# A change to a kernel

A Trainium2 kernel in raw Bass. Each change is traced through the code before it is run; then its result is given, and at the end why.

## The inputs

From the reference program:

~~~python
kernel_name = 'mk_seq_preln_d1_jaxref_r8_4bca52'
_drawn_inputs = setup_inputs
def setup_inputs(seed: int=0):
    np.random.seed(seed)
    _w = jnp.asarray
    def _L0_attn_setup():
        import jax, jax.numpy as jnp
        import numpy as np
        ROPE_BASE = 10000.0
        def _rope_tables(T, head_dim, dtype):
            inv_freq = 1.0 / ROPE_BASE ** (jnp.arange(0, head_dim, 2, dtype=jnp.float32) / head_dim)
            freqs = jnp.arange(T, dtype=jnp.float32)[:, None] * inv_freq[None, :]
            freqs = jnp.repeat(freqs, 2, axis=-1)
            return (jnp.cos(freqs).astype(dtype), jnp.sin(freqs).astype(dtype))
        def _rotate_half(x):
            x = x.reshape(x.shape[:-1] + (-1, 2))
            x1, x2 = (x[..., 0], x[..., 1])
            return jnp.stack((-x2, x1), axis=-1).reshape(x.shape[:-2] + (-1,))
        def _apply_rope(x, cos, sin):
            return x * cos[None, None] + _rotate_half(x) * sin[None, None]
        key = jax.random.key(seed)
        k1, k2, k3 = jax.random.split(key, 3)
        B, T, C = (4, 256, 128)
        x = jax.random.normal(k1, (B, T, C), dtype=jnp.float32)
        W_attn = jax.random.normal(k2, (C, 3 * C), dtype=jnp.float32) * 0.02
        W_proj = jax.random.normal(k3, (C, C), dtype=jnp.float32) * 0.02
        return {'x': x, 'W_attn': W_attn, 'W_proj': W_proj}
    _L0_attn_in = _L0_attn_setup()
    def _L0_ffn_setup():
        import jax, jax.numpy as jnp
        import numpy as np
        from jax.scipy.special import logsumexp
        EPS = 1e-06
        SINKHORN_ITERS = 8
        TEMPERATURE = 1.0
        def sinkhorn(logits):
            t = jnp.log(jnp.clip(logits, EPS)) / TEMPERATURE
            for _ in range(SINKHORN_ITERS):
                t = t - logsumexp(t, axis=-2, keepdims=True)
                t = t - logsumexp(t, axis=-1, keepdims=True)
            return jnp.exp(t)
        key = jax.random.key(seed)
        k1, k2, k3 = jax.random.split(key, 3)
        b, n, d, e, h = (4, 512, 128, 8, 1)
        x = jax.random.normal(k1, (b, n, d), dtype=jnp.float32)
        gate_w = jax.random.normal(k2, (h, d, e), dtype=jnp.float32)
        experts = jax.random.normal(k3, (e, d, d), dtype=jnp.float32) * 0.02
        return {'x': x, 'gate_w': gate_w, 'experts': experts}
    _L0_ffn_in = _L0_ffn_setup()
    _d = {'L0_attn_x': _L0_attn_in['x'], 'L0_attn_W_attn': _L0_attn_in['W_attn'], 'L0_attn_W_proj': _L0_attn_in['W_proj'], 'L0_ffn_gate_w': _L0_ffn_in['gate_w'], 'L0_ffn_experts': _L0_ffn_in['experts']}
    _x0 = _d['L0_attn_x']
    _d['L0_attn_x'] = jax.random.normal(jax.random.fold_in(jax.random.key(seed), 1), (8, 512, 128), dtype=_x0.dtype)
    del _x0
    return _d
def setup_inputs(seed=0):
    import zlib
    import numpy as np
    out = dict(_drawn_inputs(seed))
    spreads = {}
    factors = {'L0_attn_W_attn': 5.65, 'L0_attn_W_proj': 3.685}
    for name, (base, spread) in spreads.items():
        noise = np.random.default_rng([zlib.crc32(name.encode()), seed]).standard_normal(out[name].shape)
        drawn = base * np.exp(spread * noise) if base else spread * noise
        out[name] = jnp.asarray(drawn.astype(out[name].dtype))
    for name, factor in factors.items():
        out[name] = (out[name] * factor).astype(out[name].dtype)
    return out
~~~

## The kernel

This version passes the check below. Parts that the changes do not touch are left out, as marked.

~~~python
import numpy as np
import concourse.bass as bass
from concourse import mybir
from contextlib import ExitStack
F32 = mybir.dt.float32
F16 = mybir.dt.float16
BF16 = mybir.dt.bfloat16
U32 = mybir.dt.uint32
ACT = mybir.ActivationFunctionType
ALU = mybir.AluOpType
AX = mybir.AxisListType
B, T, C = 8, 512, 128
H, HD = 16, 8
E = 8
P = 128
TB = T // P
PAIRS = H // 2
TOPK = T // E
SINKHORN_ITERS = 8
MID = B * E - 2
LN_EPS = 1e-5
CLIP_EPS = 1e-6
Q_PART = [0, 0, 0, 1, 1, 2]
K_PART = [1, 0, 2, 0, 1, 0]
SLOTS = [[slice(0, 3), slice(3, 5), slice(5, 6)], [slice(1, 6, 2), slice(0, 5, 4), slice(2, 3)]]
PRODUCTS = len(Q_PART)
HEAD_ROWS = len(Q_PART) * HD
ROWS_K = 2 * HEAD_ROWS
MAX_ROW = ROWS_K
ALL_K = MAX_ROW + 4
VS = HD + 1
VKB = H * VS + 32
STEP = [("w", 8), ("n", 0), ("n", 1), ("v", 0), ("u", 0), ("w", 9), ("x", 0), ("u", 1), ("u", 2),
        ("v", 3), ("u", 3), ("mx", 0), ("v", 1), ("v", 2), ("u", 4), ("c", 0), ("x", 1), ("u", 5),
        ("c", 1), ("u", 6), ("c", 2), ("x", 2), ("u", 7), ("c", 3), ("c", 4), ("c", 5), ("x", 3),
        ("ot", 0), ("c", 6), ("u", 8), ("c", 7), ("u", 9), ("x", 4)]
LAST_V = [i for kind, i in STEP if kind == "v"][-1]
EXTRAS = {(0, 1): "xnT n", (0, 2): "q n", (0, 3): "qs n", (0, 4): "k n", (1, 0): "ks n",
          (1, 1): "yT p", (1, 2): "proj p", (1, 3): "v n", (2, 4): "xn2T p", (3, 2): "logits p"}
ROTATE = {(0, "c", 4): 0, (1, "u", 2): 1}
CUT = {(1, "x", 0): (0, 0), (1, "v", 1): (1, 0), (1, "c", 1): (1, 1), (1, "u", 6): (0, 1),
       (1, "x", 3): (1, 2)}
CUT_V = {(1, "c", 4): (0, 2)}
PART_ORDER = [(0, 0), (1, 0), (1, 1), (0, 1), (1, 2), (0, 2)]
SUBTRACT = {(1, "u", 2): (1, 0), (1, "u", 3): (0, 0), (1, "c", 1): (0, 1), (1, "u", 6): (1, 1)}
NORMALIZE = (0, "w", 9)
STATISTICS2 = (2, "w", 9)
RSTD2_AT = (2, "w", 9)
NORMALIZE2 = (2, "u", 6)
UNITS = [[(3, i, 0)] for i in range(4)] + [[(2, i, 0), (0, i, 3 * P)] for i in range(4)] + \
        [[(1, 2 * i, 0), (1, 2 * i + 1, 2 * P)] for i in range(2)]
NU = len(UNITS)
CHUNKS = [[(i, 0, 0)] for i in range(4)] + [[(i, 1, 0), (i, 3, 3 * P)] for i in range(4)] + \
         [[(2 * i, 2, 0), (2 * i + 1, 2, 2 * P)] for i in range(2)]
NC = len(CHUNKS)
AT = {(i, kb): (c, col) for c, parts in enumerate(CHUNKS) for i, kb, col in parts}
BANK = [0, 1, 2, 0, 1, 2, 0, 1, 2, 1]
BACK = [4, 2, 4, 3, 3, 3, 3, 3, 3, 2]
NZ = 8
ZEROED = {0: 2, 1: 6, 3: 6, 2: 8}
# ... lines 61 to 71 left out
MISC = _shared_bank_order()
MISC_START = ["xnT n"]
MISC_END = ["ot3 p", "yT p", "proj p", "xn2T p", "logits p"]
PREV = sum(m.endswith("p") for m in MISC)
NEXT = sum(m.endswith("n") for m in MISC)
DIRECT = 5
STORED = DIRECT * TB
SHARE = [[3], [3], [3], [2, 3], [2, 3]]
OTHERS = [[t for t in range(TB) if t not in own] for own in SHARE]
DENSE_END, DENSE_SINK = 3, SINKHORN_ITERS
def by_now(b):
    return sum(map(len, SHARE[:b + 1])), sum(map(len, OTHERS[:b + 1]))
class Batch:
    def __init__(self, b, par, prev=True, nxt=True, order=MISC):
        self.b, self.par, self.prev, self.nxt = b, par, prev, nxt
# ... lines 87 to 96 left out
    def extra(self, s, x):
        name, _, kind = EXTRAS.get((s, x), "").partition(" ")
        return name if (kind == "n" and self.nxt) or (kind == "p" and self.prev) else None
    def misc(self, name):
        return self.base + self.order.index(name)
def build(nc, x_in, w_qkv, w_swap, w_proj, gate_w, experts, rope, tri, ident, small, out):
    ctx = ExitStack()
    with ctx:
        def sb(name, shape, dt=F32):
            return ctx.enter_context(nc.sbuf_tensor(name, shape, dt))
        def sem(name):
            return ctx.enter_context(nc.semaphore(name))
        YS = sb("YS", [P, 22 * E * C])
        taken = [0]
        def arena(shape, dt=F32, keep=P):
            n = int(np.prod(shape[1:]))
            words = n if dt == F32 else n // 2
            v = YS[:, taken[0]:taken[0] + words]
            taken[0] += words
            v = v if dt == F32 else v.bitcast(dt)
            if len(shape) == 3:
                v = v.rearrange("p (a t) -> p a t", a=shape[1])
            return v
        KZ = [[arena([P, PAIRS, T], BF16) for h in range(2)] for i in range(2)]
        QP = [arena([P, PAIRS, T], BF16) for i in range(2)]
        PT = [arena([P, NC, T]) for i in range(2)]
        assert STORED * E * C <= taken[0] <= 22 * E * C
        WQKV = sb("WQKV", [P, 3 * C])
        WSWAP = sb("WSWAP", [P, 2 * C])
        WPROJ = sb("WPROJ", [P, C])
        WGATE = sb("WGATE", [P, E])
        WEXP = sb("WEXP", [P, E, C])
        ROPE = sb("ROPE", [P, 4, T])
        TRI = sb("TRI", [P, T])
        IDF = sb("IDF", [P, P])
        IDB = sb("IDB", [P, P], BF16)
        SMALL = sb("SMALL", [P, T + 2 * B * E - 2 + E])
        RANKC = sb("RANKC", [P, 2 * B * E - 2], BF16)
        ONES = sb("ONES", [P, P])
        NHALF = sb("NHALF", [P, B * TB])
        ONER = sb("ONER", [2, PAIRS * T], BF16)
        X = sb("X", [P, B * TB, C])
        LG = sb("LG", [P, B * TB, E])
        VP = [sb(f"VP{i}", [P, TB * VKB]) for i in range(2)]
        XN = sb("XN", [P, TB, C])
        XNT = sb("XNT", [P, T])
        ST = sb("ST", [P, B * TB, 6])
        MV = sb("MV", [P, B * TB, 2])
        RSTD = sb("RSTD", [P, B * TB])
        SHIFT = sb("SHIFT", [P, B * TB])
        TC = sb("TC", [P, T])
        TS = sb("TS", [P, T])
        RES = [sb(f"RES{w}", [P, T]) for w in range(2)]
        PARTS = [sb(f"PARTS{w}", [P, 3, T], BF16) for w in range(2)]
        MX = [sb(f"MX{i}", [P, 16]) for i in range(2)]
        NMX = sb("NMX", [P, 8, 2, 2], BF16)
        JUNK = [sb(f"JUNK{i}", [P, T], BF16) for i in range(3)]
        OT = sb("OT", [P, T])
        RSUM = sb("RSUM", [P, TB, 4])
        Y = sb("Y", [P, TB, C])
        YT = sb("YT", [P, T])
# ... lines 158 to 163 left out
        KT = sb("KT", [P, B, TB, E])
        PROD = sb("PROD", [P, 2, TB, B * E // 2])
        GATES = sb("GATES", [P, TB, B, E])
        SCALED = sb("SCALED", [P, B, TB, E])
        RINV = sb("RINV", [P, B * TB])
        RSC = sb("RSC", [P, B * TB])
        CSUM = sb("CSUM", [P, B, E])
        CSC = sb("CSC", [P, B, E])
        GT = [sb(f"GT{i}", [B * E, T]) for i in range(2)]
        TOPV = [sb(f"TOPV{i}", [B * E, 8]) for i in range(2)]
        TOPI = sb("TOPI", [B * E, TOPK], U32)
        TOPF = sb("TOPF", [B * E, 2, TOPK])
        IT = sb("IT", [P, B * E // 2])
        TOKEN = sb("TOKEN", [P, T], F16)
        OH = [sb(f"OH{i}", [P, T], BF16) for i in range(4)]
        RT = sb("RT", [B * E, T])
        KEY = sb("KEY", [P, TB * B, E])
        KMAX = sb("KMAX", [P, B * TB])
        HARD = sb("HARD", [P, B * TB, E])
        OPEN = sb("OPEN", [P, TB * B, E])
        W = sb("W", [P, TB * B * E])
        XS = [sb(f"XS{i}", [P, T]) for i in range(2)]
        WY = [YS[:, E * C * n:E * C * n + E * C].rearrange("p (e c) -> p e c", e=E)
# ... lines 187 to 190 left out
        CHB = ctx.enter_context(nc.psum_tensor("CHB", [P, 3 * T], F32))
        ROWB = ctx.enter_context(nc.psum_tensor("ROWB", [P, 3 * T], F32))
        CH = [CHB[:, T * i:T * i + T] for i in range(3)]
        ROWP = [ROWB[:, T * i:T * i + T] for i in range(3)]
        PVB = ctx.enter_context(nc.psum_tensor("PVB", [P, T], F32))
        MB = ctx.enter_context(nc.psum_tensor("MB", [P, T], F32))
        MBH = MB[:, :].bitcast(BF16)
        MB4 = MB[:, :].rearrange("p (a c) -> p a c", a=TB)
        SUMS = (MB, PVB)
        FIRSTB = ROWP + CH[0:2]
        EXPB = [CHB[:, 0:2 * T], ROWB[:, 0:2 * T]]
        DIRECTB = [(CH[0], CH[1]), (ROWP[0], ROWP[1]), (CH[2], PVB[:, :]), (ROWP[2], MB[:, :])]
        xn2_dram = nc.dram_tensor("xn2_scratch", [B, P, T], F32, kind="Internal").ap()
        scratch = nc.dram_tensor("parts_scratch", [2, 2, PRODUCTS, HD, 2, PAIRS, T], BF16, kind="Internal").ap()
# ... lines 205 to 209 left out
        later_weights = sem("later_weights_loaded")
        first_full = sem("first_projections")
        built = sem("constants_built")
        first_turned = sem("first_turned")
        one_rows = sem("one_rows_loaded")
        rows_ready = sem("score_rows_ready")
        row_max = sem("row_max_done")
        nmax_high = sem("minus_max_high")
        nmax_ready = sem("minus_max_ready")
        chunk_ready = sem("score_chunk_ready")
        exp_done = sem("exp_done")
        causal_done = sem("causal_done")
        pv_done = sem("pv_done")
        pv_copied = sem("pv_copied")
        misc_full = sem("misc_full")
        misc_free = sem("misc_free")
# ... lines 226 to 263 left out
        def batches(eng, one):
            one(Batch(0, 0, prev=False))
            with eng.Fori(1, B - 2, 2) as i:
                one(Batch(i, 1))
                one(Batch(i + 1, 0))
            one(Batch(B - 1, 1, nxt=False))
        def store_part(queue, b, par, w, n):
            queue.wait_ge(part[w], 3 * b + n + 1)
            dst = scratch[w, par][SLOTS[w][n]].rearrange("s d h a t -> (d h a) s t")
            queue.dma_start(dst, PARTS[w][:, n:n + 1, :].to_broadcast([P, dst.shape[1], T])).then_inc(stored[w], 16)
        def load_rows(queue, b, par, w):
            queue.wait_ge(stored[w], 48 * b + 48)
            for h in range(2):
                rows = (QP[par] if w == 0 else KZ[par][h])[:, :, :].rearrange("p a t -> p (a t)")
                queue.dma_start(rows[HEAD_ROWS * h:HEAD_ROWS * h + HEAD_ROWS, :],
                                scratch[w, par, :, :, h].rearrange("s d a t -> (s d) (a t)")).then_inc(loaded[w], 16)
        @block.sync
        def _(sp):
            xv = x_in.rearrange("b (t p) c -> b p t c", p=P)
            Xv = [X[:, TB * b:TB * b + TB, :] for b in range(B)]
            sp.dma_start(Xv[0], xv[0]).then_inc(x_first, 16)
            sp.dma_start(IDF[:, :], ident).then_inc(ident_loaded, 16)
            sp.dma_start(WQKV[:, :], w_qkv).then_inc(weights, 16)
            sp.dma_start(WSWAP[:, :], w_swap).then_inc(weights, 16)
            sp.dma_start(ROPE[:, :, :], rope).then_inc(weights, 16)
            sp.dma_start(TRI[:, :], tri).then_inc(tables, 16)
            sp.dma_start(SMALL[:, :], small).then_inc(tables, 16)
            sp.dma_start(WPROJ[:, :], w_proj).then_inc(later_weights, 16)
            sp.dma_start(WGATE[:, :], gate_w).then_inc(later_weights, 16)
            for b in range(1, B):
                sp.dma_start(Xv[b], xv[b]).then_inc(x_rest, 16)
            sp.dma_start(WEXP[:, :, :], experts.rearrange("e d o -> d e o")).then_inc(later_weights, 16)
            sp.wait_ge(built, 8)
            for i in range(2):
                for h in range(2):
                    r = MAX_ROW + 2 * h
                    sp.dma_start(KZ[i][h][r:r + 2, :, :].rearrange("p a t -> p (a t)"),
                                 ONER[:, :]).then_inc(one_rows, 16)
            for n in range(3):
                store_part(sp, 0, 0, 0, n)
            load_rows(sp, 0, 0, 0)
            def one(bt):
                if bt.nxt:
                    for w, n in PART_ORDER:
                        store_part(sp, bt.b + 1, 1 - bt.par, w, n)
                    if bt.prev:
                        sp.wait_ge(chunk_ready, 4 * NC * bt.b)
                    load_rows(sp, bt.b + 1, 1 - bt.par, 0)
                    load_rows(sp, bt.b + 1, 1 - bt.par, 1)
                if bt.prev:
                    save_xn2(bt)
            def save_xn2(bt):
                sp.wait_ge(misc_free, bt.misc("xn2T") + 1)
                sp.dma_start(xn2_dram[bass.ds(bt.b - 1, 1), :, :].rearrange("a p t -> p (a t)"),
                             XN2S[:, :]).then_inc(xn2_saved, 16)
            batches(sp, one)
            def load_xn2(b):
                sp.dma_start(XS[b % 2][:, :], xn2_dram[b]).then_inc(xs_ready[b % 2], 16)
            sp.wait_ge(xn2_saved, 16 * (B - 1))
            load_xn2(0)
            load_xn2(1)
            save_xn2(Batch(B, 0, order=MISC_END))
            for b in range(2, B):
                sp.wait_ge(y_full, TB * (b - 1))
                if b == B - 1:
                    sp.wait_ge(xn2_saved, 16 * B)
                load_xn2(b)
            for b in list(range(DIRECT, B)) + list(range(DIRECT)):
                if b >= DIRECT:
                    sp.wait_ge(chain, TB * E * (b - DIRECT + 1))
                else:
                    own, others = by_now(b)
                    own = min(own + own % 2, by_now(DIRECT - 1)[0])
                    sp.wait_ge(chain, TB * E * (B - DIRECT) + E * own)
                    sp.wait_ge(folded, 4 * others)
                sp.dma_start(out[b].rearrange("(t p) c -> p t c", p=P), X[:, TB * b:TB * b + TB, :]).then_inc(out_saved, 16)
            sp.wait_ge(out_saved, 16 * B)
        @block.tensor
        def _(pe):
            def misc(bt, name):
                n = bt.misc(name)
                if not isinstance(n, int) or n > 0:
                    pe.wait_ge(misc_free, n)
            def score_rows(b, par, s, u):
                n = 4 * NU * b + NU * s + u
                if s == 0 and u == 0:
                    pe.wait_ge(loaded[0], 32 * b + 32)
                    pe.wait_ge(loaded[1], 32 * b + 32)
                if not isinstance(b, int) or n >= BACK[u]:
                    pe.wait_ge(row_max, n + 1 - BACK[u])
                for qb, i, col in UNITS[u]:
                    pair, keys = 2 * s + i // 2, P * (qb + 1)
                    last = pe.matmul(ROWP[BANK[u]][:, col:col + keys], QP[par][0:ROWS_K, pair, P * qb:keys],
                                     KZ[par][i % 2][0:ROWS_K, pair, 0:keys], start=True, stop=True)
                last.then_inc(rows_ready, 1)
            def chunk(b, par, s, c, bt):
                n = 4 * NC * b + NC * s + c
                if c == 0:
                    pe.wait_ge(misc_free, bt.misc(f"mx{s}") + 1)
                if not isinstance(b, int) or n >= BACK[c]:
                    pe.wait_ge(exp_done, n + 1 - BACK[c])
                for i, kb, col in CHUNKS[c]:
                    pair, n = 2 * s + i // 2, T - P * kb
                    last = pe.matmul(CH[BANK[c]][:, col:col + n], KZ[par][i % 2][0:ALL_K, pair, P * kb:P * kb + P],
                                     QP[par][0:ALL_K, pair, P * kb:T], start=True, stop=True)
                last.then_inc(chunk_ready, 1)
            def values(b, par, s, kb):
                pe.wait_ge(causal_done, NZ * (4 * b + s) + ZEROED[kb])
                if kb == 0 and not (isinstance(b, int) and 4 * b + s == 0):
                    pe.wait_ge(pv_copied, 4 * b + s)
# ... lines 374 to 389 left out
            def max_rows(bt, b, s):
                misc(bt, f"mx{s}")
                pe.wait_ge(nmax_ready, 4 * b + s + 1)
                for j in range(2):
                    for qb in range(TB):
                        col = T * j + P * qb
                        last = pe.transpose(MBH[MAX_ROW:MAX_ROW + 4, col:col + P],
                                            NMX[:, 2 * qb + j, :, :].rearrange("p h n -> p (h n)"), IDB[:, :])
                last.then_inc(misc_full, 1)
            def xn_transposed(bt):
                misc(bt, "xnT")
                pe.wait_ge(xn_ready, bt.b + 2)
                transposes(lambda t: XN[:, t, :]).then_inc(misc_full, 1)
            def project(bt, name, weight):
                misc(bt, name)
                pe.matmul(MB[:, :], weight, XNT[:, :], start=True, stop=True).then_inc(misc_full, 1)
            def q(bt): project(bt, "q", WQKV[:, 0:C])
            def qs(bt): project(bt, "qs", WSWAP[:, 0:C])
            def k(bt): project(bt, "k", WQKV[:, C:2 * C])
            def ks(bt): project(bt, "ks", WSWAP[:, C:2 * C])
            def by_tiles(bt, name, src, weight, n):
                misc(bt, name)
# ... lines 412 to 415 left out
            def v(bt): by_tiles(bt, "v", XNT, WQKV[:, 2 * C:3 * C], C)
# ... lines 417 to 419 left out
            def proj(bt): by_tiles(bt, "proj", YT, WPROJ[:, :], C)
# ... lines 421 to 430 left out
            pe.wait_ge(weights, 48)
            pe.wait_ge(misc_free, 1)
            for w, bank in zip((WQKV[:, 0:C], WSWAP[:, 0:C], WQKV[:, C:2 * C], WSWAP[:, C:2 * C]), FIRSTB):
                pe.matmul(bank, w, XNT[:, :], start=True, stop=True).then_inc(first_full, 1)
            for t in range(TB):
                last = pe.matmul(FIRSTB[4][:, C * t:C * t + C], XNT[:, P * t:P * t + P], WQKV[:, 2 * C:3 * C],
                                 start=True, stop=True)
            last.then_inc(first_full, 1)
            pe.wait_ge(later_weights, 48)
            pe.wait_ge(built, 8)
            for u in range(NU):
                score_rows(0, 0, 0, u)
            pe.wait_ge(one_rows, 64)
            def one(bt):
                b, par = bt.b, bt.par
                for s in range(4):
                    nb, npar, ns = (b, par, s + 1) if s < 3 else (b + 1, 1 - par, 0)
                    vb, vpar, vs = (b, par, s - 1) if s > 0 else (b - 1, 1 - par, 3)
                    has_next, has_values = s < 3 or bt.nxt, s > 0 or bt.prev
                    for kind, i in STEP:
                        if kind == "u" and has_next:
                            score_rows(nb, npar, ns, i)
                        elif kind == "mx":
                            max_rows(bt, b, s)
                        elif kind == "c":
                            chunk(b, par, s, i, bt)
                        elif kind == "w" and has_values:
                            chunk(vb, vpar, vs, i, bt)
                        elif kind == "v" and has_values:
                            values(vb, vpar, vs, i)
                        elif kind == "ot" and has_values:
                            out_transposed(bt, vb, vs, f"ot{vs}")
                        elif kind == "x" and bt.extra(s, i):
                            extras[bt.extra(s, i)](bt)
# ... lines 465 to 530 left out
        def _(act):
            def take(bt, name, dst, src):
                act.wait_ge(misc_full, bt.misc(name) + 1)
                act.activation(dst, src, ACT.Copy).then_inc(misc_free, 1)
            def xn_taken(bt): take(bt, "xnT", XNT[:, :], MB[:, :])
# ... lines 536 to 539 left out
            def spread_v(dst, src):
                for t in range(TB):
                    last = act.activation(dst[:, t].rearrange("p (h d) -> p h d", d=VS)[:, :, 0:HD],
                                          src[:, t].rearrange("p (h d) -> p h d", d=HD), ACT.Copy)
                return last
# ... lines 545 to 550 left out
            def normalize_x2(b):
                act.wait_ge(ln2_rstd, b + 1)
                for t in range(TB):
                    last = act.activation(XN2[:, t, :], X[:, bass.ds(TB * b + t, 1), :].rearrange("p a c -> p (a c)"),
                                          ACT.Identity, scale=RSTD2[:, t:t + 1], bias=SHIFT2[:, t:t + 1])
                last.then_inc(xn2_ready, 1)
            def y_taken(bt): take(bt, "yT", YT[:, :], MB[:, :])
            def xn2_taken(bt):
                if not isinstance(bt.b, int) or bt.b > 1:
                    act.wait_ge(xn2_saved, 16 * bt.b - 16)
                take(bt, "xn2T", XN2S[:, :], MB[:, :])
            def cut(b, w, i):
                act.wait_ge(resid[w], 3 * b + i + 1)
                if i == 0 and not (isinstance(b, int) and b == 0):
                    act.wait_ge(stored[w], 48 * b)
                act.activation(PARTS[w][:, i, :], RES[w][:, :], ACT.Copy).then_inc(part[w], 1)
            def exps(b, s, c):
                act.wait_ge(chunk_ready, 4 * NC * b + NC * s + c + 1)
                if c == 0 and not (isinstance(b, int) and 4 * b + s < 2):
                    act.wait_ge(pv_done, 4 * b + s - 1)
                act.activation(PT[s % 2][:, c, :], CH[BANK[c]], ACT.Exp).then_inc(exp_done, 1)
            def max_rows_taken(bt, par, s):
                take(bt, f"mx{s}", QP[par][MAX_ROW:MAX_ROW + 4, 2 * s:2 * s + 2, :].rearrange("p a t -> p (a t)"),
                     MBH[MAX_ROW:MAX_ROW + 4, :])
            def values_taken(b, s):
                act.wait_ge(pv_done, 4 * b + s + 1)
                act.activation(OT[:, :], PVB[:, :], ACT.Copy).then_inc(pv_copied, 1)
            extras = {"xnT": xn_taken, "v": v_taken, "yT": y_taken, "xn2T": xn2_taken}
            start = Batch(-1, 1, order=MISC_START)
            xn_taken(start)
            act.wait_ge(built, 8)
            act.wait_ge(first_full, 5)
            spread_v(VP[0][:, :].rearrange("p (t v) -> p t v", t=TB)[:, :, 0:H * VS],
                     FIRSTB[4].rearrange("p (a c) -> p a c", a=TB))
# ... lines 585 to 587 left out
            def one(bt):
                for s in range(4):
                    vb, vs = (bt.b, s - 1) if s > 0 else (bt.b - 1, 3)
                    for kind, i in STEP:
                        if kind == "c":
                            exps(bt.b, s, i)
                        elif kind == "w" and (s > 0 or bt.prev):
                            exps(vb, vs, i)
                        elif kind == "mx":
                            max_rows_taken(bt, bt.par, s)
                        elif (kind, i) == ("v", LAST_V) and (s > 0 or bt.prev):
                            values_taken(vb, vs)
                        elif kind == "x" and bt.extra(s, i) in extras:
                            extras[bt.extra(s, i)](bt)
                        if bt.nxt and (s, kind, i) in CUT:
                            cut(bt.b + 1, *CUT[s, kind, i])
                        if bt.nxt and (s, kind, i) == NORMALIZE:
                            normalize_x(bt.b + 1)
                        if bt.prev and (s, kind, i) == NORMALIZE2:
                            normalize_x2(bt.b - 1)
            act.wait_ge(ln_rstd, 2)
            batches(act, one)
            end = Batch(B, 0, order=MISC_END)
            def copy_outputs(n):
                act.wait_ge(y_full, n + 1)
                act.activation(YS[:, E * C * n:E * C * n + E * C], EXPB[n % 2], ACT.Copy).then_inc(y_copied, 1)
            exps(B - 1, 3, 8)
            exps(B - 1, 3, 9)
            values_taken(B - 1, 3)
            y_taken(end)
            copy_outputs(0)
# ... lines 619 to 621 left out
            for n in range(2, STORED):
                copy_outputs(n)
            act.wait_ge(w_ready, 1)
            order = [(b, t) for b in range(DIRECT) for t in OTHERS[b]]
            for j, (b, t) in enumerate(order):
                if j >= 2:
                    act.wait_ge(folded, 4 * (j - 2) + 1)
                for e in range(E):
                    last = act.activation(WY[j % 2][:, e, :], outputs(TB * b + t, e), ACT.Copy, scale=weight(b, t, e))
                last.then_inc(weighted, 1)
        @block.gpsimd
        def _(pool):
            pool.memset(NHALF[:, :], -0.5)
            pool.memset(ONES[:, :], 1.0).then_inc(built, 1)
            def rstd(n, stats, mv, dst, shift, done):
                pool.wait_ge(stats, n)
                pool.nop(nofuse=True)
                pool.tensor_scalar(dst, mv[:, :, 1], LN_EPS, None, ALU.add)
                pool.tensor_scalar(shift, mv[:, :, 0], -1.0, None, ALU.mult)
                pool.drain()
                pool.tensor_tensor(dst, dst, NHALF[:, 0:dst.shape[1]], ALU.pow)
                pool.drain()
                pool.tensor_tensor(shift, shift, dst, ALU.mult).then_inc(done, 1)
            def rotate(bt, w):
                b = bt.b + 1
                pool.wait_ge(misc_free, bt.misc(("qs", "ks")[w]) + 1)
                if not (isinstance(b, int) and b == 0):
                    pool.wait_ge(part[w], 3 * b)
                pool.tensor_tensor(RES[w][:, :], TC[:, :], TS[:, :], ALU.add).then_inc(resid[w], 1)
            def subtract(b, w, i):
                pool.wait_ge(part[w], 3 * b + i + 1)
                pool.tensor_tensor(RES[w][:, :], RES[w][:, :], PARTS[w][:, i, :], ALU.subtract).then_inc(resid[w], 1)
            def causal(b, s, z):
                c = z + 2 if z >= 2 else 2 * z + 1
                pool.wait_ge(exp_done, 4 * NC * b + NC * s + c + 1)
                pool.nop(nofuse=True)
                if z < 2:
                    v = PT[s % 2][:, c - 1:c + 1, 0:P]
                else:
                    cols = [col // P for _, _, col in CHUNKS[c]]
                    v = PT[s % 2][:, c, :].rearrange("p (a t) -> p a t", a=TB)[:, 0:TB:cols[1] - cols[0], :]
                pool.affine_select(out=v, in_=v, pattern=[[0, 2], [1, P]], compare_op=ALU.is_ge, fill=0.0,
                                   base=0, channel_multiplier=-1).then_inc(causal_done, 1)
            rstd(1, ln_stats, MV[:, 0:TB], RSTD[:, 0:TB], SHIFT[:, 0:TB], ln_rstd)
            pool.memset(ONER[:, :], 1.0).then_inc(built, 1)
            for i in range(2):
                pool.memset(KZ[i][1][:, :, :].rearrange("p a t -> p (a t)").bitcast(U32), 0).then_inc(built, 1)
            rstd(2, ln_stats, MV[:, TB:], RSTD[:, TB:], SHIFT[:, TB:], ln_rstd)
            def one(bt):
                for s in range(4):
                    for kind, i in STEP:
                        vb, vs = (bt.b, s - 1) if s > 0 else (bt.b - 1, 3)
                        if kind == "c" and (i >= 4 or i % 2 == 1):
                            causal(bt.b, s, i - 2 if i >= 4 else i // 2)
                        if kind == "w" and (s > 0 or bt.prev):
                            causal(vb, vs, i - 2)
                        if bt.nxt and (s, kind, i) in ROTATE:
                            rotate(bt, ROTATE[s, kind, i])
                        if bt.nxt and (s, kind, i) in SUBTRACT:
                            subtract(bt.b + 1, *SUBTRACT[s, kind, i])
                        if bt.prev and (s, kind, i) == RSTD2_AT:
                            rstd(bt.b, ln2_stats, MV2, RSTD2[:, :], SHIFT2[:, :], ln2_rstd)
            batches(pool, one)
            causal(B - 1, 3, 6)
            causal(B - 1, 3, 7)
            rstd(B, ln2_stats, MV2, RSTD2[:, :], SHIFT2[:, :], ln2_rstd)
            order = [(b, t) for b in range(DIRECT) for t in OTHERS[b]]
            for j, (b, t) in enumerate(order):
                x = X[:, TB * b + t, :]
                pool.wait_ge(weighted, j + 1)
                pool.tensor_tensor(SUM4[:, :, :], WY[j % 2][:, 0:4, :], WY[j % 2][:, 4:8, :], ALU.add).then_inc(folded, 1)
                pool.wait_ge(folded, 4 * j + 1)
                pool.tensor_tensor(SUM2[:, :, :], SUM4[:, 0:2, :], SUM4[:, 2:4, :], ALU.add).then_inc(folded, 1)
                pool.wait_ge(folded, 4 * j + 2)
                pool.tensor_tensor(SUM1[:, :], SUM2[:, 0, :], SUM2[:, 1, :], ALU.add).then_inc(folded, 1)
                pool.wait_ge(folded, 4 * j + 3)
                pool.tensor_tensor(x, SUM1[:, :], x, ALU.add).then_inc(folded, 1)
        @block.vector
        def _(dve):
            dve.memset(KZ[0][0][:, :, :].rearrange("p a t -> p (a t)").bitcast(U32), 0).then_inc(built, 1)
            dve.memset(KZ[1][0][:, :, :].rearrange("p a t -> p (a t)").bitcast(U32), 0).then_inc(built, 1)
            def tile_of(b, t):
                return X[:, bass.ds(4 * b + t, 1), :].rearrange("p a c -> p (a c)")
            def statistics(tiles, st, mv, done):
                for t, x in enumerate(tiles):
                    dve.bn_stats(out=st[:, t, :], in_=x)
                dve.drain()
                for t in range(len(tiles)):
                    last = dve.bn_aggr(out=mv[:, t, :], in_=st[:, t, :])
                last.then_inc(done, 1)
# ... lines 712 to 716 left out
            def turn(bt, name, i, w, dst):
                b = bt.b + 1
                if i % 2 == 0:
                    if w == 1:
                        dve.wait_ge(resid[0], 3 * b + 1)
                    elif not (isinstance(b, int) and b == 0):
                        dve.wait_ge(resid[1], 3 * b - 2)
                dve.wait_ge(misc_full, bt.misc(name) + 1)
                dve.tensor_tensor(dst[:, :], MB[:, :], ROPE[:, i, :], ALU.mult).then_inc(misc_free, 1)
            def row_maxima(b, s, u):
                dve.wait_ge(rows_ready, 4 * NU * b + NU * s + u + 1)
                dve.nop(nofuse=True)
                for qb, i, col in UNITS[u]:
                    n = P * (qb + 1)
                    last = dve.tensor_tensor_reduce(out=JUNK[BANK[u]][:, col:col + n], in0=ROWP[BANK[u]][:, col:col + n],
                                                    in1=TRI[:, T - n:T], scale=1.0, scalar=-3e38,
                                                    op0=ALU.add, op1=ALU.max,
                                                    accum_out=MX[s % 2][:, 4 * qb + i:4 * qb + i + 1])
                last.then_inc(row_max, 1)
            def minus_max(b, s, half):
                mx = MX[s % 2][:, :].rearrange("p (a h) -> p a h", h=2)
                if half == 0:
                    dve.wait_ge(row_max, NU * (4 * b + s + 1))
                    dve.tensor_scalar(NMX[:, :, :, 0], mx, -1.0, None, ALU.mult).then_inc(nmax_high, 1)
                else:
                    dve.wait_ge(nmax_high, 4 * b + s + 1)
                    dve.scalar_tensor_tensor(out=NMX[:, :, :, 1], in0=mx, scalar=-1.0, in1=NMX[:, :, :, 0],
                                             op0=ALU.mult, op1=ALU.subtract).then_inc(nmax_ready, 1)
            def out_taken(bt, s):
                o = MB[:, :].rearrange("p (t i r) -> p t i r", t=TB, i=4)
                y = Y[:, :, 32 * s:32 * s + 32].rearrange("p t (i d) -> p t i d", i=4)
                dve.wait_ge(misc_full, bt.misc(f"ot{s}") + 1)
                dve.reciprocal(RSUM[:, :, :], o[:, :, :, HD])
                dve.drain()
                dve.tensor_tensor(y, o[:, :, :, 0:HD], RSUM[:, :, :].unsqueeze(3).to_broadcast([P, TB, 4, HD]),
                                  ALU.mult).then_inc(misc_free, 1)
            def add_attention(bt):
                dve.wait_ge(misc_full, bt.misc("proj") + 1)
                xt = X[:, bass.ds(4 * (bt.b - 1), TB), :].rearrange("p t c -> p (t c)")
                dve.tensor_tensor(xt, MB[:, :], xt, ALU.add).then_inc(misc_free, 1)
            def statistics2(bt):
                b = bt.b - 1
                dve.wait_ge(misc_free, bt.misc("proj") + 1)
                dve.nop(nofuse=True)
                statistics([tile_of(b, t) for t in range(TB)], ST2, MV2, ln2_stats)
            def clip_logits(bt):
                dve.wait_ge(misc_full, bt.misc("logits") + 1)
                dve.tensor_scalar(LG[:, bass.ds(4 * (bt.b - 1), TB), :].rearrange("p t e -> p (t e)"),
                                  MB[:, 0:TB * E], CLIP_EPS, None, ALU.max).then_inc(misc_free, 1)
# ... lines 766 to 818 left out
            def one(bt):
                b, par = bt.b, bt.par
                for s in range(4):
                    nb, npar, ns = (b, par, s + 1) if s < 3 else (b + 1, 1 - par, 0)
                    has_next, has_values = s < 3 or bt.nxt, s > 0 or bt.prev
                    for kind, i in STEP:
                        if kind == "u" and has_next:
                            row_maxima(nb, ns, i)
                        elif kind == "n":
                            minus_max(b, s, i)
                        elif kind == "ot" and has_values:
                            out_taken(bt, (s - 1) % 4)
                        elif kind == "x" and bt.extra(s, i) in extras:
                            extras[bt.extra(s, i)](bt)
                        if bt.nxt and (s, kind, i) in CUT_V:
                            cut(bt.b + 1, *CUT_V[s, kind, i])
                        if bt.prev and (s, kind, i) == STATISTICS2:
                            statistics2(bt)
# ... lines 837 to 905 left out
            ROUNDS = TOPK // 8
# ... lines 907 to 968 left out
_OUT = (B, T, C)
def _layout():
    d, half, pair = np.meshgrid(np.arange(HD), np.arange(2), np.arange(PAIRS), indexing="ij")
# ... lines 972 to 991 left out
def kernel(L0_attn_x, L0_attn_W_attn, L0_attn_W_proj, L0_ffn_gate_w, L0_ffn_experts):
# ... lines 993 to 1006 left out
    args = [nc.dram_tensor(f"in_{name}", a.shape, mybir.dt.from_np(a.dtype), kind="ExternalInput").ap()
            for name, a in arrays.items()]
    out = nc.dram_tensor("out_0", _OUT, F32, kind="ExternalOutput").ap()
# ... lines 1010 to 1013 left out
~~~

## The check

Each version is built for the chip and then run in the instruction-level simulator with its race detector on. The run must end, and the outputs must be finite and agree with the reference within bounds. A version can fail by a data race, a semaphore race, a deadlock, NaN or inf, wrong values, a read of memory that it has not written, or a refusal by the build. The simulator fills memory that was never written with NaN and refuses most reads of bytes that still belong to an earlier tile. The race detector takes semaphore waits and drains, with what follows from them, as order. Queue order serves between TensorE's matmuls and transposes, except in the row-tile case below; on another engine it does not order a compute instruction's write after an earlier compute instruction's read, whatever the distance. It also counts as data races, when nothing orders them, two engines on one PSUM bank and 32-partition quadrant, reads included; two matmuls from different row tiles of one tiling mode into one bank and quadrant; and two Pool instructions in which different Q7 cores both read or both write the same 16 partitions, the cores being counted from each operand's start partition. A wait on an engine's compute instruction covers its earlier compute instructions. Most reads of SBUF or PSUM bytes last written under another tensor's name are refused, padding included.

## Change 1, to the kernel above

~~~diff
--- before.py
+++ after.py
@@ -25,15 +25,15 @@
 SLOTS = [[slice(0, 3), slice(3, 5), slice(5, 6)], [slice(1, 6, 2), slice(0, 5, 4), slice(2, 3)]]
 PRODUCTS = len(Q_PART)
 HEAD_ROWS = len(Q_PART) * HD
-ROWS_K = 2 * HEAD_ROWS
-MAX_ROW = ROWS_K
-ALL_K = MAX_ROW + 4
+HALF = P // 2
+MAX_ROW = HEAD_ROWS
+ALL_K = MAX_ROW + 2
 VS = HD + 1
 VKB = H * VS + 32
-STEP = [("w", 8), ("n", 0), ("n", 1), ("v", 0), ("u", 0), ("w", 9), ("x", 0), ("u", 1), ("u", 2),
-        ("v", 3), ("u", 3), ("mx", 0), ("v", 1), ("v", 2), ("u", 4), ("c", 0), ("x", 1), ("u", 5),
-        ("c", 1), ("u", 6), ("c", 2), ("x", 2), ("u", 7), ("c", 3), ("c", 4), ("c", 5), ("x", 3),
-        ("ot", 0), ("c", 6), ("u", 8), ("c", 7), ("u", 9), ("x", 4)]
+STEP = [("n", 0), ("n", 1), ("w", 6), ("w", 7), ("mx", 0), ("u", 0), ("u", 1), ("v", 0), ("w", 8), ("w", 9),
+        ("x", 0), ("u", 2), ("u", 3), ("v", 3), ("x", 1), ("c", 0), ("c", 1), ("v", 1), ("u", 4), ("u", 5),
+        ("v", 2), ("c", 2), ("c", 3), ("x", 2), ("u", 6), ("u", 7), ("c", 4), ("c", 5), ("ot", 0), ("x", 3),
+        ("u", 8), ("u", 9), ("x", 4)]
 LAST_V = [i for kind, i in STEP if kind == "v"][-1]
 EXTRAS = {(0, 1): "xnT n", (0, 2): "q n", (0, 3): "qs n", (0, 4): "k n", (1, 0): "ks n",
           (1, 1): "yT p", (1, 2): "proj p", (1, 3): "v n", (2, 4): "xn2T p", (3, 2): "logits p"}
@@ -48,10 +48,10 @@
 RSTD2_AT = (2, "w", 9)
 NORMALIZE2 = (2, "u", 6)
 UNITS = [[(3, i, 0)] for i in range(4)] + [[(2, i, 0), (0, i, 3 * P)] for i in range(4)] + \
-        [[(1, 2 * i, 0), (1, 2 * i + 1, 2 * P)] for i in range(2)]
+        [[(1, i, 0), (1, i + 2, 2 * P)] for i in range(2)]
 NU = len(UNITS)
 CHUNKS = [[(i, 0, 0)] for i in range(4)] + [[(i, 1, 0), (i, 3, 3 * P)] for i in range(4)] + \
-         [[(2 * i, 2, 0), (2 * i + 1, 2, 2 * P)] for i in range(2)]
+         [[(i, 2, 0), (i + 2, 2, 2 * P)] for i in range(2)]
 NC = len(CHUNKS)
 AT = {(i, kb): (c, col) for c, parts in enumerate(CHUNKS) for i, kb, col in parts}
 BANK = [0, 1, 2, 0, 1, 2, 0, 1, 2, 1]
@@ -117,10 +117,10 @@
             if len(shape) == 3:
                 v = v.rearrange("p (a t) -> p a t", a=shape[1])
             return v
-        KZ = [[arena([P, PAIRS, T], BF16) for h in range(2)] for i in range(2)]
+        KP = [arena([P, PAIRS, T], BF16) for i in range(2)]
         QP = [arena([P, PAIRS, T], BF16) for i in range(2)]
         PT = [arena([P, NC, T]) for i in range(2)]
-        assert STORED * E * C <= taken[0] <= 22 * E * C
+        assert taken[0] <= 22 * E * C
         WQKV = sb("WQKV", [P, 3 * C])
         WSWAP = sb("WSWAP", [P, 2 * C])
         WPROJ = sb("WPROJ", [P, C])
@@ -149,7 +149,8 @@
         RES = [sb(f"RES{w}", [P, T]) for w in range(2)]
         PARTS = [sb(f"PARTS{w}", [P, 3, T], BF16) for w in range(2)]
         MX = [sb(f"MX{i}", [P, 16]) for i in range(2)]
-        NMX = sb("NMX", [P, 8, 2, 2], BF16)
+        NMX = sb("NMX", [P, TB * 2, 2, 2], BF16)
+        MXR = [sb(f"MXR{i}", [8, T], BF16) for i in range(2)]
         JUNK = [sb(f"JUNK{i}", [P, T], BF16) for i in range(3)]
         OT = sb("OT", [P, T])
         RSUM = sb("RSUM", [P, TB, 4])
@@ -216,6 +217,7 @@
         row_max = sem("row_max_done")
         nmax_high = sem("minus_max_high")
         nmax_ready = sem("minus_max_ready")
+        max_loaded = sem("max_rows_loaded")
         chunk_ready = sem("score_chunk_ready")
         exp_done = sem("exp_done")
         causal_done = sem("causal_done")
@@ -274,8 +276,8 @@
         def load_rows(queue, b, par, w):
             queue.wait_ge(stored[w], 48 * b + 48)
             for h in range(2):
-                rows = (QP[par] if w == 0 else KZ[par][h])[:, :, :].rearrange("p a t -> p (a t)")
-                queue.dma_start(rows[HEAD_ROWS * h:HEAD_ROWS * h + HEAD_ROWS, :],
+                rows = (QP, KP)[w][par][HALF * h:HALF * h + HEAD_ROWS, :, :]
+                queue.dma_start(rows.rearrange("p a t -> p (a t)"),
                                 scratch[w, par, :, :, h].rearrange("s d a t -> (s d) (a t)")).then_inc(loaded[w], 16)
         @block.sync
         def _(sp):
@@ -293,25 +295,36 @@
             for b in range(1, B):
                 sp.dma_start(Xv[b], xv[b]).then_inc(x_rest, 16)
             sp.dma_start(WEXP[:, :, :], experts.rearrange("e d o -> d e o")).then_inc(later_weights, 16)
-            sp.wait_ge(built, 8)
+            sp.wait_ge(built, 2)
             for i in range(2):
                 for h in range(2):
-                    r = MAX_ROW + 2 * h
-                    sp.dma_start(KZ[i][h][r:r + 2, :, :].rearrange("p a t -> p (a t)"),
+                    r = HALF * h + MAX_ROW
+                    sp.dma_start(KP[i][r:r + 2, :, :].rearrange("p a t -> p (a t)"),
                                  ONER[:, :]).then_inc(one_rows, 16)
             for n in range(3):
                 store_part(sp, 0, 0, 0, n)
             load_rows(sp, 0, 0, 0)
+            def load_max(bt, s):
+                sp.wait_ge(misc_free, bt.misc(f"mx{s}") + 1)
+                for h in range(2):
+                    r = HALF * h + MAX_ROW
+                    sp.dma_start(QP[bt.par][r:r + 2, 2 * s:2 * s + 2, :],
+                                 MXR[s % 2][4 * h:4 * h + 4, :]).then_inc(max_loaded, 16)
             def one(bt):
+                load_max(bt, 0)
+                load_max(bt, 1)
                 if bt.nxt:
                     for w, n in PART_ORDER:
                         store_part(sp, bt.b + 1, 1 - bt.par, w, n)
+                load_max(bt, 2)
+                if bt.nxt:
                     if bt.prev:
                         sp.wait_ge(chunk_ready, 4 * NC * bt.b)
                     load_rows(sp, bt.b + 1, 1 - bt.par, 0)
                     load_rows(sp, bt.b + 1, 1 - bt.par, 1)
                 if bt.prev:
                     save_xn2(bt)
+                load_max(bt, 3)
             def save_xn2(bt):
                 sp.wait_ge(misc_free, bt.misc("xn2T") + 1)
                 sp.dma_start(xn2_dram[bass.ds(bt.b - 1, 1), :, :].rearrange("a p t -> p (a t)"),
@@ -351,21 +364,23 @@
                     pe.wait_ge(loaded[1], 32 * b + 32)
                 if not isinstance(b, int) or n >= BACK[u]:
                     pe.wait_ge(row_max, n + 1 - BACK[u])
+                    pe.nop(nofuse=True)
                 for qb, i, col in UNITS[u]:
-                    pair, keys = 2 * s + i // 2, P * (qb + 1)
-                    last = pe.matmul(ROWP[BANK[u]][:, col:col + keys], QP[par][0:ROWS_K, pair, P * qb:keys],
-                                     KZ[par][i % 2][0:ROWS_K, pair, 0:keys], start=True, stop=True)
+                    pair, keys, r = 2 * s + i // 2, P * (qb + 1), HALF * (i % 2)
+                    last = pe.matmul(ROWP[BANK[u]][:, col:col + keys], QP[par][r:r + HEAD_ROWS, pair, P * qb:keys],
+                                     KP[par][r:r + HEAD_ROWS, pair, 0:keys], start=True, stop=True)
                 last.then_inc(rows_ready, 1)
             def chunk(b, par, s, c, bt):
                 n = 4 * NC * b + NC * s + c
                 if c == 0:
-                    pe.wait_ge(misc_free, bt.misc(f"mx{s}") + 1)
+                    pe.wait_ge(max_loaded, 32 * (4 * b + s + 1))
                 if not isinstance(b, int) or n >= BACK[c]:
                     pe.wait_ge(exp_done, n + 1 - BACK[c])
+                    pe.nop(nofuse=True)
                 for i, kb, col in CHUNKS[c]:
-                    pair, n = 2 * s + i // 2, T - P * kb
-                    last = pe.matmul(CH[BANK[c]][:, col:col + n], KZ[par][i % 2][0:ALL_K, pair, P * kb:P * kb + P],
-                                     QP[par][0:ALL_K, pair, P * kb:T], start=True, stop=True)
+                    pair, n, r = 2 * s + i // 2, T - P * kb, HALF * (i % 2)
+                    last = pe.matmul(CH[BANK[c]][:, col:col + n], KP[par][r:r + ALL_K, pair, P * kb:P * kb + P],
+                                     QP[par][r:r + ALL_K, pair, P * kb:T], start=True, stop=True)
                 last.then_inc(chunk_ready, 1)
             def values(b, par, s, kb):
                 pe.wait_ge(causal_done, NZ * (4 * b + s) + ZEROED[kb])
@@ -390,11 +405,9 @@
             def max_rows(bt, b, s):
                 misc(bt, f"mx{s}")
                 pe.wait_ge(nmax_ready, 4 * b + s + 1)
-                for j in range(2):
-                    for qb in range(TB):
-                        col = T * j + P * qb
-                        last = pe.transpose(MBH[MAX_ROW:MAX_ROW + 4, col:col + P],
-                                            NMX[:, 2 * qb + j, :, :].rearrange("p h n -> p (h n)"), IDB[:, :])
+                for qb in range(TB):
+                    last = pe.transpose(MBH[0:8, P * qb:P * qb + P],
+                                        NMX[:, 2 * qb:2 * qb + 2, :, :].rearrange("p h n j -> p (h n j)"), IDB[:, :])
                 last.then_inc(misc_full, 1)
             def xn_transposed(bt):
                 misc(bt, "xnT")
@@ -437,7 +450,7 @@
                                  start=True, stop=True)
             last.then_inc(first_full, 1)
             pe.wait_ge(later_weights, 48)
-            pe.wait_ge(built, 8)
+            pe.wait_ge(built, 4)
             for u in range(NU):
                 score_rows(0, 0, 0, u)
             pe.wait_ge(one_rows, 64)
@@ -569,16 +582,17 @@
                 if c == 0 and not (isinstance(b, int) and 4 * b + s < 2):
                     act.wait_ge(pv_done, 4 * b + s - 1)
                 act.activation(PT[s % 2][:, c, :], CH[BANK[c]], ACT.Exp).then_inc(exp_done, 1)
-            def max_rows_taken(bt, par, s):
-                take(bt, f"mx{s}", QP[par][MAX_ROW:MAX_ROW + 4, 2 * s:2 * s + 2, :].rearrange("p a t -> p (a t)"),
-                     MBH[MAX_ROW:MAX_ROW + 4, :])
+            def max_rows_taken(bt, s):
+                if not isinstance(bt.b, int) or 4 * bt.b + s >= 2:
+                    act.wait_ge(max_loaded, 32 * (4 * bt.b + s - 1))
+                take(bt, f"mx{s}", MXR[s % 2][:, :], MBH[0:8, 0:T])
             def values_taken(b, s):
                 act.wait_ge(pv_done, 4 * b + s + 1)
                 act.activation(OT[:, :], PVB[:, :], ACT.Copy).then_inc(pv_copied, 1)
             extras = {"xnT": xn_taken, "v": v_taken, "yT": y_taken, "xn2T": xn2_taken}
             start = Batch(-1, 1, order=MISC_START)
             xn_taken(start)
-            act.wait_ge(built, 8)
+            act.wait_ge(built, 4)
             act.wait_ge(first_full, 5)
             spread_v(VP[0][:, :].rearrange("p (t v) -> p t v", t=TB)[:, :, 0:H * VS],
                      FIRSTB[4].rearrange("p (a c) -> p a c", a=TB))
@@ -594,7 +608,7 @@
                         elif kind == "w" and (s > 0 or bt.prev):
                             exps(vb, vs, i)
                         elif kind == "mx":
-                            max_rows_taken(bt, bt.par, s)
+                            max_rows_taken(bt, s)
                         elif (kind, i) == ("v", LAST_V) and (s > 0 or bt.prev):
                             values_taken(vb, vs)
                         elif kind == "x" and bt.extra(s, i) in extras:
@@ -611,8 +625,8 @@
             def copy_outputs(n):
                 act.wait_ge(y_full, n + 1)
                 act.activation(YS[:, E * C * n:E * C * n + E * C], EXPB[n % 2], ACT.Copy).then_inc(y_copied, 1)
-            exps(B - 1, 3, 8)
-            exps(B - 1, 3, 9)
+            for c in range(6, NC):
+                exps(B - 1, 3, c)
             values_taken(B - 1, 3)
             y_taken(end)
             copy_outputs(0)
@@ -664,8 +678,6 @@
                                    base=0, channel_multiplier=-1).then_inc(causal_done, 1)
             rstd(1, ln_stats, MV[:, 0:TB], RSTD[:, 0:TB], SHIFT[:, 0:TB], ln_rstd)
             pool.memset(ONER[:, :], 1.0).then_inc(built, 1)
-            for i in range(2):
-                pool.memset(KZ[i][1][:, :, :].rearrange("p a t -> p (a t)").bitcast(U32), 0).then_inc(built, 1)
             rstd(2, ln_stats, MV[:, TB:], RSTD[:, TB:], SHIFT[:, TB:], ln_rstd)
             def one(bt):
                 for s in range(4):
@@ -682,8 +694,8 @@
                         if bt.prev and (s, kind, i) == RSTD2_AT:
                             rstd(bt.b, ln2_stats, MV2, RSTD2[:, :], SHIFT2[:, :], ln2_rstd)
             batches(pool, one)
-            causal(B - 1, 3, 6)
-            causal(B - 1, 3, 7)
+            for z in range(4, NZ):
+                causal(B - 1, 3, z)
             rstd(B, ln2_stats, MV2, RSTD2[:, :], SHIFT2[:, :], ln2_rstd)
             order = [(b, t) for b in range(DIRECT) for t in OTHERS[b]]
             for j, (b, t) in enumerate(order):
@@ -698,8 +710,6 @@
                 pool.tensor_tensor(x, SUM1[:, :], x, ALU.add).then_inc(folded, 1)
         @block.vector
         def _(dve):
-            dve.memset(KZ[0][0][:, :, :].rearrange("p a t -> p (a t)").bitcast(U32), 0).then_inc(built, 1)
-            dve.memset(KZ[1][0][:, :, :].rearrange("p a t -> p (a t)").bitcast(U32), 0).then_inc(built, 1)
             def tile_of(b, t):
                 return X[:, bass.ds(4 * b + t, 1), :].rearrange("p a c -> p (a c)")
             def statistics(tiles, st, mv, done):
@@ -727,20 +737,20 @@
                 dve.wait_ge(rows_ready, 4 * NU * b + NU * s + u + 1)
                 dve.nop(nofuse=True)
                 for qb, i, col in UNITS[u]:
-                    n = P * (qb + 1)
+                    n, m = P * (qb + 1), 4 * qb + 2 * (i % 2) + i // 2
                     last = dve.tensor_tensor_reduce(out=JUNK[BANK[u]][:, col:col + n], in0=ROWP[BANK[u]][:, col:col + n],
                                                     in1=TRI[:, T - n:T], scale=1.0, scalar=-3e38,
                                                     op0=ALU.add, op1=ALU.max,
-                                                    accum_out=MX[s % 2][:, 4 * qb + i:4 * qb + i + 1])
+                                                    accum_out=MX[s % 2][:, m:m + 1])
                 last.then_inc(row_max, 1)
             def minus_max(b, s, half):
-                mx = MX[s % 2][:, :].rearrange("p (a h) -> p a h", h=2)
+                mx = MX[s % 2][:, :].rearrange("p (a j) -> p a j", j=2)
                 if half == 0:
                     dve.wait_ge(row_max, NU * (4 * b + s + 1))
-                    dve.tensor_scalar(NMX[:, :, :, 0], mx, -1.0, None, ALU.mult).then_inc(nmax_high, 1)
+                    dve.tensor_scalar(NMX[:, :, 0, :], mx, -1.0, None, ALU.mult).then_inc(nmax_high, 1)
                 else:
                     dve.wait_ge(nmax_high, 4 * b + s + 1)
-                    dve.scalar_tensor_tensor(out=NMX[:, :, :, 1], in0=mx, scalar=-1.0, in1=NMX[:, :, :, 0],
+                    dve.scalar_tensor_tensor(out=NMX[:, :, 1, :], in0=mx, scalar=-1.0, in1=NMX[:, :, 0, :],
                                              op0=ALU.mult, op1=ALU.subtract).then_inc(nmax_ready, 1)
             def out_taken(bt, s):
                 o = MB[:, :].rearrange("p (t i r) -> p t i r", t=TB, i=4)
~~~

### Trace

1. Hunks in order.
 - Constants: HALF=64, MAX_ROW=48, ALL_K=50. STEP is reordered, chunks 6 and 7 become "w" steps, and "c" stops at 5.
 - UNITS and CHUNKS 8, 9 pair heads i and i+2.
 - KZ (four arenas) becomes KP (two), and the lower bound of the assert goes.
 - NMX keeps its size; MXR adds two [8, 512] BF16 tiles. Semaphore `max_loaded` is new.
 - `load_rows` puts head halves at partitions 0 and 64.
 - SP waits `built` 2, loads one-rows into KP, and gains `load_max` at four places.
 - PE: operands start at partition 0 or 64, nops follow two waits, chunk 0 waits `max_loaded`, four transposes go into MBH[0:8], and `built` is 4.
 - ACT: `max_rows_taken` writes MXR, `built` is 4, and the tail runs exps 6..9.
 - Pool: two memsets go, and the causal tail is 4..7. DVE: two memsets go, and the MX column order changes.

2. Space. The arena is now KP 2*2048 + QP 4096 + PT 2*5120 = 18432 words of 22528, so the assert holds. `copy_outputs` reaches slot 19, which is still inside YS. MXR adds 2048 bytes per partition. Tiles at 158-163 and 187-190 are left out, so no exact total forms. Nothing printed shows an overflow.

3. Do different row tiles meet in one bank? Units 4..7 hold heads i,i; units 8, 9 hold (0,2) and (1,3). These have equal parity, so one row tile per unit. Chunks behave alike. Across units, unit 3 (bank 0, BACK 3) waits for row_max n-2, which covers unit 0. Unit 9 (bank 1, BACK 2) waits n-1, covering unit 7. Unit 0 of the next step (BACK 4) covers unit 6, unit 1 (BACK 2) covers unit 9, and unit 2 (BACK 4) covers unit 8. Each bank is read out before another row tile writes it. Closed.

4. Does the maximum reach the right row? `m = 4*qb + 2*(i%2) + i//2` gives a=2qb+h and j=i//2, while NMX is [a, n, j]. The transpose of "(h n j)" puts row 4h+2n+j in MBH. `MXR[4h:4h+4]` flattens as (n, j, t), and the destination `QP[r:r+2, 2s:2s+2, :]` also flattens as (n, pair, t). Values agree. Shapes [2,2,512] and [4,512] hold 2048 elements each; whether the builder wants equal shapes is not shown.

5. Is MXR overwritten too early? ACT at 4b+s waits `max_loaded` 32*(4b+s-1), which is both loads of index 4b+s-2, the previous user of that slot. Index 4b+s-1 can be issued by SP only after its own `misc_free`. Could its increments fill the count? SP loads s=1 after s=0 without waiting for completion. However, PE's `max_rows` and the misc order place transposes far apart, and chunk 0 of each s waits the full `max_loaded` count. No failure is followed here.

6. Removed memsets: `built` loses 2 on Pool and 2 on DVE, so 8 becomes 4, which agrees with PE and ACT. The printed increments were 6 of 8, so two come from left-out lines, and the Pool block is printed whole. SP's `built` 2 could therefore be met by ONES plus one of those increments before `pool.memset(ONER...)`, which sits behind `ln_stats`. Where those two increments stand is left out. This is a possible race, not a proven one.

7. The new STEP against tables that did not change. CUT, CUT_V, SUBTRACT and ROTATE are keyed by step. Old order in s=1: x0, v1, c0, x1, c1, u6, x3. New order: x0, u2, u3, v3, x1, c0, c1, v1, u4, u5, v2, c2, c3, x2, u6, u7, c4, c5, ot, x3. Is the order of cuts still 0, 1, 2 per w?
 - `(1,"x",0): (0,0)` comes first.
 - `(1,"c",1): (1,1)` comes second.
 - `(1,"v",1): (1,0)` comes third.
 So ACT meets cut (1,1) before cut (1,0).

8. Follow it at batch 0, next batch 1. ACT's `one` at s=1, step c1 does `exps(0,1,1)`, then `cut(1, 1, 1)`: `act.wait_ge(resid[w], 3 * b + i + 1)`, meaning resid[1] >= 5. Who raises resid[1]? Batch 0 leaves it at 3, which fits turn's `resid[1], 3*b - 2` and the rotate and subtract counts. Pool at (1,"u",2) runs `rotate(bt, 1)`, giving 4, then `subtract(1, 1, 0)`: `pool.wait_ge(part[w], 3 * b + i + 1)`, meaning part[1] >= 4, and only then raises resid[1] to 5.

9. Who raises part[1] to 4? The first three increments belong to batch 0, as `store_part` for `stored[1]` counts them. The fourth for batch 1 is `cut(1,1,0)`, at ("v",1) on ACT, later in the same in-order queue than the blocked wait. The DVE cut in CUT_V is (0,2), for w=0 at c4, and cannot help. So ACT at c1 waits for Pool's subtract, Pool waits for part[1], and the increment is behind ACT's own wait. The cycle closes.

10. Could a surplus from batch 0 break it? The batch-0 starter lines (first_cut, first_subtract) are left out. The printed waits `3*b` in `rotate` (part[1] >= 3 before RES is overwritten) and `3*b+n+1` in `store_part` fix three per batch. A surplus would have broken the passing version's ordering. The cycle stands.

11. Remaining consequences: PE soon stops on `exp_done`, DVE on resid[0], and SP on part[1] in `store_part`. Nothing frees them.

12. Other order checks. For w=0: cut (0,0) at x0, subtract (0,0) at u3, cut (0,1) at u6, subtract (0,1) on Pool at c1. Pool would do subtract (0,1) before reaching u6. It waits part[0] 3b+2, from ACT's u6 cut, and nothing on ACT before u6 except the (1,1) fault needs Pool's later work beyond causal counts. Causal z=0 precedes it at c1, but values v1 for the previous s need only earlier causals. The tails 6..9 and causal 4..7 match the STEP split.

13. Weighing: the early `built` wait on SP is possible but rests on left-out lines. The swapped cuts stop ACT and Pool on every schedule in the first batch. The forecast is a deadlock there.

Verdict before the run: it deadlocks (chance of passing: 4 in 100).

### Result

The version failed with a semaphore race.

~~~text
SemaphoreRace: SP (I-70) waits for semaphore $107 constants_built >= 2, which can be met by Pool (I-3928) (incremented it to 1), Pool (I-3937) (incremented it to 2) and also by Pool (I-3928) (incremented it to 1), DVE (I-4696) (incremented it to 3), DVE (I-4697) (incremented it to 4): on hardware the wait may pass after either.
~~~

## Trying a fix

Step 6 found this: SP's `built` count of 2 needs Pool's I-3928 and I-3937, but I-3928 with DVE's I-4696 and I-4697 also meets it. SP needs all four increments. Steps 7 to 9 found a second fault, cut (1,1) before (1,0), mended at its key.

~~~diff
--- before.py
+++ after.py
@@ -39,5 +39,5 @@
           (1, 1): "yT p", (1, 2): "proj p", (1, 3): "v n", (2, 4): "xn2T p", (3, 2): "logits p"}
 ROTATE = {(0, "c", 4): 0, (1, "u", 2): 1}
-CUT = {(1, "x", 0): (0, 0), (1, "v", 1): (1, 0), (1, "c", 1): (1, 1), (1, "u", 6): (0, 1),
+CUT = {(1, "x", 0): (0, 0), (1, "v", 3): (1, 0), (1, "c", 1): (1, 1), (1, "u", 6): (0, 1),
        (1, "x", 3): (1, 2)}
 CUT_V = {(1, "c", 4): (0, 2)}
@@ -296,5 +296,5 @@
                 sp.dma_start(Xv[b], xv[b]).then_inc(x_rest, 16)
             sp.dma_start(WEXP[:, :, :], experts.rearrange("e d o -> d e o")).then_inc(later_weights, 16)
-            sp.wait_ge(built, 2)
+            sp.wait_ge(built, 4)
             for i in range(2):
                 for h in range(2):
~~~

A count of 4 takes every increment of `built`, so no subset meets it, and PE and ACT already wait for 4. With its key at ("v", 3), cut (1,0) follows Pool's rotate at ("u", 2) and precedes cut (1,1), so both waits can end. The cuts and subtracts then form no cycle. What remains is a hidden fault in the reordered steps, above all in the left-out bank order and the tails, which makes passing likely but not sure. Chance of passing: 77 in 100.

The patched version passed the check.

The check passed with both hunks together. The count of 4 cures the race but also makes SP wait for two DVE increments, from lines left out, that its copy of `ONER` does not use. "SP needs all four increments" holds of the count and not of the data: the copy reads only `ONER`, but even a count of 3 can be met by I-3928 and the two DVE increments. The key move was never run alone; `("c", 0)` also precedes `("c", 1)`. The patched version was not run on a chip.

## Why change 1 failed

A count that different sets of increments can meet proves only the increments that every such set holds. An increment that a wait did not count is safe when it is ordered after the wait, or after the increments that the wait counted. The message shows two DVE increments that are ordered after neither, so the count of 2 did not prove Pool's memset of `ONER`. In the kernel before the change, `sp.wait_ge(built, 8)` asked for every increment, so no subset could meet it.

The second rule is from the code: a cut must not stand in ACT's queue behind a cut whose `resid` wait needs it. The old `STEP` kept ("v", 1) ahead of ("c", 1).

A chip could be harmed by the first fault. The Trainium skill's overview says engines have separate instruction streams and synchronize only through semaphores, so the DMA could read `ONER` before it is written and put stale bytes in the rows of `KP` that multiply the maximum rows of `QP`. Whether timing would show it was not run.

The trace in hindsight. Step 6 reached the fault, then called it "a possible race, not a proven one", and step 13 ranked it below the deadlock. For this checker, possible is enough. The Pool block was printed whole with only two increments, while PE and ACT waited for 4, so a wait for 2 was a partial count over more than one engine. SP's wait also stands in its prologue, long before batch 0's s=1.

The swapped cuts of steps 7 to 9 recount correctly: resid[1] stays at 4 while 5 is wanted. No run showed that deadlock by itself. The patched version lacks it, since `(1, "v", 3): (1, 0)` precedes `(1, "c", 1): (1, 1)` in the new `STEP`.

Step 5 closed loosely on distance. The closing line is `pe.wait_ge(max_loaded, 32 * (4 * b + s + 1))`, which PE passes before the next `max_rows`.

To carry over. When a change lowers a wait on a semaphore that several engines increment, compare it with the total: a wait for part of it proves only the increments that every set that can meet it holds, and it is safe when each of the others is ordered after the wait or after the increments counted. A race possible at an early wait can be reported ahead of a later deadlock, as it was here.
